# A change to a kernel

A Trainium2 kernel in Tile for eight cores. Each change is traced through the code before it is run; then its result is given, and at the end why.

## The inputs

From the reference program:

~~~python
kernel_name = 'mk_audio_tower_d1_tok_audfeat512_r4_d92cd5'
~~~

The reference program's inputs, by name, type and shape, before any split over the cores:

~~~text
x: bfloat16 [16, 750, 128]
L0_tok_W1: bfloat16 [128, 512]
L0_tok_b1: bfloat16 [512]
L0_tok_W2: bfloat16 [512, 512]
L0_tok_b2: bfloat16 [512]
L0_tok_W3: bfloat16 [512, 1]
L0_tok_b3: bfloat16 [1]
L0_attn_gamma: bfloat16 [128]
L0_attn_beta: bfloat16 [128]
L0_attn_wq1: bfloat16 [512, 128]
L0_attn_wqd: bfloat16 [512, 3]
L0_attn_wk1: bfloat16 [512, 128]
L0_attn_wkd: bfloat16 [512, 3]
L0_attn_wv1: bfloat16 [512, 128]
L0_attn_wvd: bfloat16 [512, 3]
L0_attn_wout: bfloat16 [128, 512]
L0_ffn_gate_w: bfloat16 [128, 16]
L0_ffn_w1: bfloat16 [16, 128, 512]
L0_ffn_b1: bfloat16 [16, 512]
L0_ffn_w2: bfloat16 [16, 512, 128]
L0_ffn_b2: bfloat16 [16, 128]
L0_ffn_sw1: bfloat16 [128, 512]
L0_ffn_sb1: bfloat16 [512]
L0_ffn_sw2: bfloat16 [512, 128]
L0_ffn_sb2: bfloat16 [128]
~~~

## The kernel

This version passes the check below.

~~~python
import math
import numpy as np
import concourse.bass as bass
import concourse.tile as tile
from concourse import mybir
from concourse.kernels.custom_comms.mesh import tile_mesh_alltoall_device
from concourse.replica_groups import PhysicalAddress, get_dma_mask_from_physical, logical_to_physical_core_id
F32 = mybir.dt.float32
F16 = mybir.dt.float16
I32 = mybir.dt.int32
BF16 = mybir.dt.bfloat16
ALU = mybir.AluOpType
ACT = mybir.ActivationFunctionType
AX = mybir.AxisListType
P = 125
GROUPS = [list(range(8))]
EPS = 1e-5
K = 15
NIT = 5
OFF = [0, 125, 375]
POFF = [0, 375, 625]
def input_shard_spec():
    return {"x": (("core_a", "core_b", "hbm"), None, None)}
def _bf16(a):
    import ml_dtypes
    return np.ascontiguousarray(np.asarray(a, np.float32).astype(ml_dtypes.bfloat16))
def kernel(tc, ins, outs):
    nc = tc.nc
    out = outs[0]
    V, S, G, T = nc.vector, nc.scalar, nc.gpsimd, nc.tensor
    def inl(name, arr):
        return nc.inline_tensor(arr, name=name)
    c_ident = inl("c_ident", _bf16(np.eye(128)))
    c_ident16 = inl("c_ident16", np.eye(128).astype(np.float16))
    c_f32 = np.zeros((P, 2 * P + 375 + 1), np.float32)
    c_f32[:, 0:P] = np.triu(np.ones((P, P)), 1)
    c_f32[:, P:2 * P] = 1.0
    c_f32[:, 2 * P:2 * P + 375] = -np.arange(375)
    c_f32[:, 2 * P + 375] = -0.5
    c_f32 = inl("c_f32", c_f32)
    slopes = [2.0 ** -(i + 1) for i in range(8)]
    j = np.arange(375)
    sel = np.zeros((128, 4, 375), np.float32)
    for par in range(2):
        for hh in range(4):
            sl = slopes[2 * hh + par]
            b = 64 * par
            sel[b + hh, hh] = 1.0
            sel[b + 4 + hh, hh] = 1.0
            sel[b + 8, hh] = sl
            sel[b + 9, hh] = sl
            sel[b + 10, hh] = sl * (j // 128 * 128)
            sel[b + 11, hh] = sl * (j % 128)
    c_sel = inl("c_sel", _bf16(sel))
    mc = np.zeros((P, 3, 128), np.float32)
    for ic in range(3):
        i = ic * P + np.arange(P)
        for b in (0, 64):
            mc[:, ic, b + 8] = -(i // 128 * 128)
            mc[:, ic, b + 9] = -(i % 128)
            mc[:, ic, b + 10] = 1
            mc[:, ic, b + 11] = 1
    c_m = inl("c_m", _bf16(mc))
    cm4 = np.zeros((128, 4, P), np.float32)
    g, a = np.arange(64)[:, None], np.arange(P)[None, :]
    for b in (0, 64):
        cm4[b:b + 64, 0] = (a // 2 == g)
        cm4[b:b + 64, 1] = np.where(a < 2 * g, -1e30, 0.0)
        cm4[b:b + 64, 2] = (a == 2 * g + 1)
        cm4[b:b + 64, 3] = np.where(a == 2 * g, -1e30, 0.0)
    c_mask = inl("c_mask", _bf16(cm4))
    steps_k = np.concatenate([np.repeat((np.arange(K) + 1) * 2.0 ** (-5 * i), 48) for i in range(NIT)])
    c_k = inl("c_k", _bf16(np.broadcast_to(np.concatenate([np.ones(P), steps_k]), (P, P + 48 * K * NIT))))
    pm = np.zeros((P, 3, 3, P), np.float32)
    for t in range(375):
        pm[t % P, t // P, t % 3, t // 3] = 1.0
    c_perm = inl("c_perm", pm.astype(np.float16))
    c_iota = inl("c_iota", np.broadcast_to(np.arange(64) + 512.0, (P, 64)).astype(np.float16))
    c_tri = inl("c_tri", _bf16(np.triu(np.ones((P, P)), 1) + 512.0 * np.eye(P)))
    bs = np.zeros((128, 2), np.float32)
    bs[:64, 0] = 1.0
    bs[64:, 1] = 1.0
    c_bs = inl("c_bs", np.tile(bs, (1, 3)))
    with tc.tile_pool(name="cst", bufs=1) as cst, tc.tile_pool(name="work", bufs=2) as wk, \
            tc.tile_pool(name="att", bufs=2) as at, \
            tc.tile_pool(name="ps", bufs=4, space=bass.MemoryType.PSUM) as ps, \
            tc.tile_pool(name="ps2", bufs=2, space=bass.MemoryType.PSUM) as ps2:
        def p1(shape, dt=F32):
            return ps.tile(shape, dt, name="p1", tag="p1")
        def p2(shape, dt=F32):
            return ps2.tile(shape, dt, name="p2", tag="p2")
        def row(ap):
            flat = ap[:] if len(ap.shape) == 1 else ap[:, :].flatten()
            return flat.rearrange("(r c) -> r c", c=128)
        tk_cm = tc.tile_pool(name="tok", bufs=1)
        tk = tk_cm.__enter__()
        rows_a = cst.tile([12, 128], BF16, name="rows_a")
        nc.scalar.dma_start(out=rows_a[0:4, :], in_=row(ins["L0_tok_b1"]))
        x_sb = cst.tile([P, 2, 6, 128], BF16, name="x_sb")
        nc.sync.dma_start(out=x_sb[:, 0], in_=ins["x"][0].rearrange("(p k) c -> p k c", k=6))
        nc.scalar.dma_start(out=rows_a[4:8, :], in_=row(ins["L0_tok_b2"]))
        ident = cst.tile([128, 128], BF16, name="ident")
        nc.sync.dma_start(out=ident[:], in_=c_ident[:, :])
        nc.scalar.dma_start(out=rows_a[8:12, :], in_=row(ins["L0_tok_W3"]))
        w1t = cst.tile([128, 512], BF16, name="w1t")
        nc.sync.dma_start(out=w1t[:], in_=ins["L0_tok_W1"][:, :])
        one1 = wk.tile([1, 8], F32, name="one1", bufs=1)
        V.memset(one1[:], 0.0)
        S.activation(one1[:], one1[:], ACT.Gelu)
        nc.sync.dma_start(out=x_sb[:, 1], in_=ins["x"][1].rearrange("(p k) c -> p k c", k=6))
        w2t = cst.tile([128, 4, 512], BF16, name="w2t")
        nc.sync.dma_start(out=w2t[:], in_=ins["L0_tok_W2"][:, :].rearrange("(k p) d -> p k d", p=128))
        wq_n, wd_n = [], []
        ident16 = cst.tile([128, 128], F16, name="ident16")
        for t in "qkv":
            w = cst.tile([128, 4, 128], BF16, name=f"w{t}n")
            nc.sync.dma_start(out=w[:], in_=ins[f"L0_attn_w{t}1"][:, :].rearrange("(k p) c -> p k c", p=128))
            wq_n.append(w)
            d = tk.tile([128, 512, 3], BF16, name=f"w{t}dn")
            nc.sync.dma_start(out=d[:].rearrange("p d c -> p (d c)"), in_=ins[f"L0_attn_w{t}d"][:, :].flatten()
                              .rearrange("(a f) -> a f", a=1).broadcast_to((128, 1536)))
            wd_n.append(d)
            if t == "q":
                nc.sync.dma_start(out=ident16[:], in_=c_ident16[:, :])
        b3 = cst.tile([P, 1], BF16, name="b3")
        nc.sync.dma_start(out=b3[:], in_=ins["L0_tok_b3"][:].rearrange("(a b) -> a b", a=1).broadcast_to((P, 1)))
        cf = cst.tile([P, 2 * P + 376], F32, name="cf")
        nc.sync.dma_start(out=cf[:], in_=c_f32[:, :])
        stri, ones, negio, mhalf = cf[:, 0:P], cf[:, P:2 * P], cf[:, 2 * P:2 * P + 375], cf[:, 2 * P + 375:2 * P + 376]
        rows_b = cst.tile([70, 128], BF16, name="rows_b")
        r = 0
        where = {}
        for key in ("L0_attn_gamma", "L0_attn_beta", "L0_ffn_sb1", "L0_ffn_b1"):
            n = math.prod(ins[key].shape) // 128
            nc.sync.dma_start(out=rows_b[r:r + n, :], in_=row(ins[key]))
            where[key] = 12 + r
            r += n
        wo_n = cst.tile([128, 512], BF16, name="wo_n")
        nc.sync.dma_start(out=wo_n[:], in_=ins["L0_attn_wout"][:, :])
        selt = cst.tile([128, 4, 375], BF16, name="selt")
        nc.sync.dma_start(out=selt[:], in_=c_sel[:, :, :])
        cmask = cst.tile([128, 4, P], BF16, name="cmask")
        nc.sync.dma_start(out=cmask[:], in_=c_mask[:, :, :])
        Mt = [cst.tile([P, 3, 128], BF16, name=f"Mt{b}") for b in range(2)]
        for b in range(2):
            nc.sync.dma_start(out=Mt[b][:], in_=c_m[:, :, :])
        gw = cst.tile([128, 16], BF16, name="gw")
        nc.sync.dma_start(out=gw[:], in_=ins["L0_ffn_gate_w"][:, :])
        sw1 = cst.tile([128, 512], BF16, name="sw1")
        nc.sync.dma_start(out=sw1[:], in_=ins["L0_ffn_sw1"][:, :])
        sw2 = cst.tile([128, 4, 128], BF16, name="sw2")
        nc.sync.dma_start(out=sw2[:], in_=ins["L0_ffn_sw2"][:, :].rearrange("(k p) c -> p k c", p=128))
        bb2 = cst.tile([17, 128], BF16, name="bb2")
        nc.sync.dma_start(out=bb2[0:16, :], in_=ins["L0_ffn_b2"][:, :])
        nc.sync.dma_start(out=bb2[16:17, :], in_=ins["L0_ffn_sb2"][:].rearrange("(a b) -> a b", a=1))
        kio = cst.tile([P, P + 48 * K], BF16, name="kio")
        nc.sync.dma_start(out=kio[:], in_=c_k[:, 0:P + 48 * K])
        onesb = kio[:, 0:P]
        perm = cst.tile([P, 3, 3, P], F16, name="perm")
        nc.sync.dma_start(out=perm[:], in_=c_perm[:, :, :, :])
        iotaX = cst.tile([P, 64], F16, name="iotaX")
        nc.sync.dma_start(out=iotaX[:], in_=c_iota[:, :])
        tri = cst.tile([P, P], BF16, name="tri")
        nc.sync.dma_start(out=tri[:], in_=c_tri[:, :])
        bsel = cst.tile([128, 3, 2], F32, name="bsel")
        nc.sync.dma_start(out=bsel[:].rearrange("p n b -> p (n b)"), in_=c_bs[:, :])
        idp = cst.tile([P, 3, 4, P + 8], F16, name="idp")
        cols = cst.tile([128, 82], F32, name="cols")
        w3c = cst.tile([128, 4], BF16, name="w3c")
        where["L0_tok_b1"], where["L0_tok_b2"] = 0, 4
        def cols_a():
            pc = p1([128, 12], BF16)
            T.transpose(pc[:], rows_a[:], ident[:12, :12])
            V.tensor_copy(cols[:, 0:12], pc[:])
            V.tensor_copy(w3c[:], pc[:, 8:12])
        def cols_b():
            pc = p1([128, 70], BF16)
            T.transpose(pc[:], rows_b[:], ident[:70, :70])
            V.tensor_copy(cols[:, 12:82], pc[:])
        def col(key, i):
            r0 = where[key]
            return cols[:, r0 + i:r0 + i + 1]
        D = tk.tile([P, 3, 375], F32, name="D")
        for ic in range(3):
            G.iota(D[:, ic, :], pattern=[[1, 375]], base=-ic * P, channel_multiplier=-1, allow_small_or_imprecise_dtypes=True)
            G.affine_select(D[:, ic, :], D[:, ic, :], pattern=[[-1, 375]], compare_op=ALU.is_ge, fill=-3.0e38,
                            base=ic * P, channel_multiplier=1)
        tab = cst.tile([P, 8, 750], F32, name="tab")
        for h in range(8):
            for ic in range(3):
                w = (ic + 1) * P
                G.tensor_scalar(tab[:, h, OFF[ic]:OFF[ic] + w], D[:, ic, 0:w], slopes[h], 1.0, ALU.mult, ALU.mult)
        for n in range(3):
            G.tensor_copy(idp[:, n, :, 0:P], ident16[:P, :P].unsqueeze(1).broadcast_to((P, 4, P)))
        xT = tk.tile([128, 2, 6, P], BF16, name="xT")
        xneg = tk.tile([P, 2, 6, 128], BF16, name="xneg")
        h1 = tk.tile([128, 4, 1500], F16, name="h1")
        h2 = tk.tile([128, 4, 1500], F16, name="h2")
        xTf = xT[:].rearrange("p b k c -> p (b k c)")
        def transp_x(b):
            pt = p2([128, 2, 1024], BF16)
            for k in range(6):
                T.transpose(pt[:, k // 3, (k % 3) * 128:(k % 3) * 128 + P], x_sb[:, b, k, :], ident[:P, :P])
            for h in range(2):
                V.tensor_copy(xT[:, b, 3 * h:3 * h + 3, :], pt[:, h, 0:384].rearrange("p (k c) -> p k c", c=128)[:, :, 0:P])
            V.tensor_scalar(xneg[:, b], x_sb[:, b], -1.0, None, ALU.mult)
        def layer1(b, d):
            pm = p2([128, 2, 512])
            for q in range(2):
                T.matmul(pm[:, q, 0:375], w1t[:, d * 128:(d + 1) * 128], xTf[:, b * 750 + q * 375: b * 750 + q * 375 + 375])
            S.activation(h1[:, d, b * 750:(b + 1) * 750].rearrange("p (q c) -> p q c", q=2), pm[:, :, 0:375], ACT.Gelu,
                         bias=col("L0_tok_b1", d))
        def layer2(b, d):
            pm = p2([128, 2, 512])
            for k in range(4):
                for q in range(2):
                    T.matmul(pm[:, q, 0:375], w2t[:, k, d * 128:(d + 1) * 128],
                             h1[:, k, b * 750 + q * 375: b * 750 + q * 375 + 375], start=(k == 0), stop=(k == 3))
            S.activation(h2[:, d, b * 750:(b + 1) * 750].rearrange("p (q c) -> p q c", q=2), pm[:, :, 0:375], ACT.Gelu,
                         bias=col("L0_tok_b2", d))
        pzs = {}
        def zpart(b, d):
            if d == 0:
                pzs[b] = p1([P, 6])
            for k in range(6):
                T.matmul(pzs[b][:, k:k + 1], h2[:, d, b * 750 + k * P: b * 750 + (k + 1) * P], w3c[:, d:d + 1],
                         start=(d == 0 and k == 0), stop=(d == 3), skip_group_check=True)
        wT = {t: cst.tile([128, 3, 512], F16, name=f"wT{t}") for t in "qkv"}
        woT = cst.tile([128, 4, 128], BF16, name="woT")
        def fold():
            for ti, t in enumerate("qkv"):
                pt = p1([128, 512], BF16)
                for k in range(4):
                    T.transpose(pt[:, k * 128:(k + 1) * 128], wq_n[ti][:, k, :], ident[:])
                yield
                for tap in range(3):
                    V.scalar_tensor_tensor(wT[t][:, tap, :], pt[:], 0.125 if t == "q" else 1.0, wd_n[ti][:, :, tap], ALU.mult, ALU.mult)
                    yield
            pt = p1([128, 512], BF16)
            for k in range(4):
                T.transpose(pt[:, k * 128:(k + 1) * 128], wo_n[:, k * 128:(k + 1) * 128], ident[:])
            V.tensor_copy(woT[:].rearrange("p k c -> p (k c)"), pt[:])
            yield
        b3h = cst.tile([P, 1], F32, name="b3h")
        V.tensor_scalar(b3h[:], b3[:], 0.5, None, ALU.mult)
        h0 = cst.tile([P, 2, 3, 128], F32, name="h0")
        xnT = cst.tile([128, 2, 377], F16, name="xnT")
        V.memset(xnT[:, :, 0:2], 0.0)
        mv = cst.tile([P, 2, 3, 2], F32, name="mv")
        rstd = cst.tile([P, 2, 3], F32, name="rstd")
        vv = cst.tile([P, 2, 3], F32, name="vv")
        def rsqrt_b(b, mul, add):
            V.tensor_scalar(vv[:, b], mv[:, b, :, 1], mul, add, ALU.mult, ALU.add)
            G.tensor_tensor(rstd[:, b], vv[:, b], mhalf.broadcast_to((P, 3)), ALU.pow)
        def resample(b):
            pz = pzs[b]
            imp = wk.tile([P, 6], F32, name="imp")
            S.activation(imp[:], pz[:], ACT.Tanh, bias=b3h[:], scale=0.5)
            if b:
                S.activation(one1[:], one1[:], ACT.Exp)
            V.tensor_scalar(imp[:], imp[:], 0.5, 0.5 + 1e-5, ALU.mult, ALU.add)
            rs = wk.tile([P, 1], F32, name="rs")
            V.reduce_sum(rs[:], imp[:], axis=AX.X)
            pp = p1([P, 2])
            T.matmul(pp[:, 0:1], stri, rs[:])
            T.matmul(pp[:, 1:2], ones, rs[:])
            cs = wk.tile([P, 7], F32, name="cs")
            V.tensor_copy(cs[:, 0:1], pp[:, 0:1])
            V.tensor_tensor_scan(cs[:, 1:7], ones[:, 0:6], imp[:], cs[:, 0:1], ALU.mult, ALU.add)
            sc = wk.tile([P, 1], F32, name="sc")
            V.reciprocal(sc[:], pp[:, 1:2])
            V.tensor_scalar(cs[:], cs[:], sc[:], 375.0, ALU.mult, ALU.mult)
            us, Cs = [], []
            for k in range(7):
                u = tk.tile([P, 375], F16, name="u", bufs=7)
                V.tensor_scalar(u[:], negio, cs[:, k:k + 1], 1.0, ALU.add, ALU.min)
                us.append(u)
                if not b:
                    Cs.append(tk.tile([P, 375], F16, name="C", bufs=7))
                    (S.activation(Cs[k][:], u[:], ACT.Relu) if k % 2 else V.tensor_scalar(Cs[k][:], u[:], 0.0, None, ALU.max))
            yield
            if b:
                for k in range(7):
                    Cs.append(tk.tile([P, 375], F16, name="C", bufs=7))
                    S.activation(Cs[k][:], us[k][:], ACT.Relu)
                    if k in (2, 4):
                        yield
                yield
            px = p1([P, 3, 128])
            first = True
            for k in range(7):
                for n in range(3):
                    cc = Cs[k][:, n * P:(n + 1) * P]
                    if k > 0:
                        T.matmul(px[:, n, :], cc, x_sb[:, b, k - 1, :], start=first, stop=(k == 6), skip_group_check=True)
                        first = False
                    if k < 6:
                        T.matmul(px[:, n, :], cc, xneg[:, b, k, :], start=first, stop=False, skip_group_check=True)
                        first = False
                yield
            (S.copy if b else V.tensor_copy)(h0[:, b], px[:])
            if b:
                yield
            for n in range(3):
                st = wk.tile([P, 6], F32, name="st")
                V.bn_stats(st[:], h0[:, b, n, :])
                V.bn_aggr(mv[:, b, n, :], st[:])
            rsqrt_b(b, 1.0 + EPS, EPS * EPS + EPS)
            yield
            for n in range(3):
                xn = wk.tile([P, 128], F16, name="xn")
                V.tensor_scalar(xn[:], h0[:, b, n, :], mv[:, b, n, 0:1], rstd[:, b, n:n + 1], ALU.subtract, ALU.mult)
                pt = p1([128, P], F16)
                T.transpose(pt[:], xn[:], ident16[:P, :P])
                o = xnT[:, b, 2 + n * P:2 + (n + 1) * P]
                if b:
                    S.activation(o, pt[:], ACT.Identity, bias=col("L0_attn_beta", 0), scale=col("L0_attn_gamma", 0))
                else:
                    V.tensor_scalar(o, pt[:], col("L0_attn_gamma", 0), col("L0_attn_beta", 0), ALU.mult, ALU.add)
                yield
        def steps(g, n=1):
            for _ in range(n):
                next(g, None)
        def drain(*gs):
            gs = list(gs)
            while gs:
                for g in list(gs):
                    try:
                        next(g)
                    except StopIteration:
                        gs.remove(g)
        zw = wk.tile([128, 512], BF16, name="zw", bufs=1)
        V.memset(zw[:], 0.0)
        def warm(n, w=512):
            pw = p2([128, 2, 512])
            for i in range(n):
                T.matmul(pw[:, i % 2, 0:w], zw[:, 0:128], zw[:, 0:w])
        warm(5)
        fo = fold()
        transp_x(0)
        cols_a()
        for d in range(4):
            layer1(0, d)
            if d == 1:
                transp_x(1)
        for d in range(4):
            layer2(0, d)
            steps(fo, 2)
            if d:
                zpart(0, d - 1)
        layer1(1, 0)
        zpart(0, 3)
        rs0 = resample(0)
        steps(rs0)
        cols_b()
        for d in range(1, 4):
            layer1(1, d)
            steps(fo, 2)
        steps(rs0, 2)
        for d in range(4):
            layer2(1, d)
            if d:
                zpart(1, d - 1)
            steps(rs0, 3)
        drain(rs0)
        zpart(1, 3)
        drain(fo)
        warm(8)
        h3 = cst.tile([P, 2, 3, 128], F32, name="h3")
        qks, vts, PTs, Rs = {}, {}, {}, {}
        def qkv(b):
            qk = at.tile([128, 2, 4, 375], F16, name="qk", tag="qk")
            qks[b] = qk
            for d in range(4):
                for ti, t in enumerate("qk"):
                    pm = p1([128, 375])
                    for tap in range(3):
                        T.matmul(pm[:], wT[t][:, tap, d * 128:(d + 1) * 128], xnT[:, b, tap:tap + 375],
                                 start=(tap == 0), stop=(tap == 2))
                    S.copy(qk[:, ti, d, :], pm[:])
                    yield
            vt = at.tile([P, 3, 8, 65], F16, name="vt")
            vts[b] = vt
            V.memset(vt[:, :, :, 64:65], 1.0)
            for jc in range(3):
                pm = p1([P, 512])
                for tap in range(3):
                    T.matmul(pm[:], xnT[:, b, tap + jc * P: tap + (jc + 1) * P], wT["v"][:, tap, :],
                             start=(tap == 0), stop=(tap == 2))
                S.copy(vt[:, jc, :, 0:64], pm[:].rearrange("p (h c) -> p h c", c=64))
                yield
        def smax(b):
            qk = qks[b]
            mx = wk.tile([P, 3, 8], F32, name="mxs")
            for hp in range(4):
                for ic in range(3):
                    w = (ic + 1) * P
                    if b:
                        pss = [p1([P, w])[:] for _ in range(2)]
                    else:
                        pair = p2([P, 2, 512])
                        pss = [pair[:, par, 0:w] for par in range(2)]
                    for par in range(2):
                        sl = slice(64 * par, 64 * par + 64)
                        T.matmul(pss[par], qk[sl, 0, hp, ic * P:(ic + 1) * P], qk[sl, 1, hp, 0:w])
                    for par in range(2):
                        h = 2 * hp + par
                        junk = at.tile([P, 375], F32, name="junk")
                        V.tensor_tensor_reduce(junk[:, 0:w], pss[par], tab[:, h, OFF[ic]:OFF[ic] + w], scale=1.0,
                                               scalar=-3.0e38, op0=ALU.add, op1=ALU.max, accum_out=mx[:, ic, h:h + 1])
                    yield
            R = at.tile([128, 375], BF16, name="R")
            Rs[b] = R
            for par in range(2):
                lo = Mt[b][:, :, 64 * par:64 * par + 4]
                V.tensor_scalar(lo, mx[:, :, par::2], -1.0, None, ALU.mult)
                V.scalar_tensor_tensor(Mt[b][:, :, 64 * par + 4:64 * par + 8], mx[:, :, par::2], -1.0, lo, ALU.mult, ALU.subtract)
            yield
            for ic in range(3):
                pt = p1([128, P], BF16)
                T.transpose(pt[:], Mt[b][:, ic, :], ident[:P, :P])
                V.tensor_copy(R[:, ic * P:(ic + 1) * P], pt[:])
            yield
        def expo(b):
            qk, R = qks[b], Rs[b]
            PT = at.tile([P, 8, 750], F16, name="PT", tag="PT")
            PTs[b] = PT
            sls = [slice(0, 64), slice(64, 128)]
            for hp in range(4):
                for blk in ((0,), (1, 2)):
                    pm = p2([P, 2, 512])
                    for jc in blk:
                        i0 = jc * P
                        w = 375 - i0
                        o = POFF[jc] - POFF[blk[0]]
                        for par in range(2):
                            T.matmul(pm[:, par, o:o + w], qk[sls[par], 1, hp, i0:i0 + P], qk[sls[par], 0, hp, i0:375],
                                     start=(jc < 2), stop=False, skip_group_check=True)
                        for par in range(2):
                            T.matmul(pm[:, par, o:o + w], selt[sls[par], hp, i0:i0 + P], R[sls[par], i0:375], start=False, stop=False,
                                     skip_group_check=True)
                        for m in range(2):
                            for par in range(2):
                                T.matmul(pm[:, par, o:o + P], cmask[sls[par], 2 * m, :], cmask[sls[par], 2 * m + 1, :], start=False,
                                         stop=(m == 1), skip_group_check=True)
                    S.activation(PT[:, 2 * hp:2 * hp + 2, POFF[blk[0]]:POFF[blk[0]] + 375], pm[:, :, 0:375], ACT.Exp)
                    yield
        ons, oTs = {}, {}
        def weigh(b, ic, a):
            PT, vt = PTs[b], vts[b]
            if a == 0:
                ons[b, ic] = wk.tile([P, 8, 64], F16, name="on", bufs=4)
            on = ons[b, ic]
            po = p1([P, 4, 65])
            for hh in range(4):
                h = 4 * a + hh
                for jc in range(ic + 1):
                    o = POFF[jc] + (ic - jc) * P
                    T.matmul(po[:, hh, :], PT[:, h, o:o + P], vt[:, jc, h, :], start=(jc == 0), stop=(jc == ic))
            yield
            rc = wk.tile([P, 4], F32, name="rc", bufs=3)
            V.reciprocal(rc[:], po[:, :, 64])
            V.tensor_tensor(on[:, 4 * a:4 * a + 4, :], po[:, :, 0:64], rc[:].unsqueeze(2).broadcast_to((P, 4, 64)), ALU.mult)
        def heads(b, ic, a):
            drain(weigh(b, ic, a))
        def tail(b, ic):
            onf = ons[b, ic][:].rearrange("p h c -> p (h c)")
            pt = p1([128, 4, 128], F16)
            for k in range(4):
                T.transpose(pt[:, k, 0:P], onf[:, k * 128:(k + 1) * 128], ident16[:P, :P])
            oT = wk.tile([128, 4, P], F16, name="oT", bufs=3)
            oTs[b, ic] = oT
            S.copy(oT[:], pt[:, :, 0:P])
        def project(b, ic):
            pr = p1([P, 128])
            for k in range(4):
                T.matmul(pr[:], oTs[b, ic][:, k, :], woT[:, k, :], start=(k == 0), stop=(k == 3))
            yield
            V.tensor_tensor(h3[:, b, ic, :], pr[:], h0[:, b, ic, :], ALU.add)
            yield
            st = wk.tile([P, 6], F32, name="st")
            V.bn_stats(st[:], h3[:, b, ic, :])
            yield
            V.bn_aggr(mv[:, b, ic, :], st[:])
            yield
            V.tensor_scalar(vv[:, b, ic:ic + 1], mv[:, b, ic, 1:2], 1.0, EPS, ALU.mult, ALU.add)
            G.tensor_tensor(rstd[:, b, ic:ic + 1], vv[:, b, ic:ic + 1], mhalf, ALU.pow)
            G.tensor_copy(h316[:, b, ic, :], h3[:, b, ic, :])
            yield
        def proj(b, ic):
            drain(project(b, ic))
        def gate(b, ic):
            c = 3 * b + ic
            V.tensor_scalar(x3[:, c, :], h3[:, b, ic, :], mv[:, b, ic, 0:1], rstd[:, b, ic:ic + 1], ALU.subtract, ALU.mult)
            yield
            pt = p1([128, P], F16)
            T.transpose(pt[:], x3[:, c, :], ident16[:P, :P])
            S.copy(x3T[:, c * P:(c + 1) * P], pt[:])
            yield
            pl = p1([P, 16])
            last["logit"] = T.matmul(pl[:], x3T[:, c * P:(c + 1) * P], gwn[:])
            V.tensor_reduce(nmx[:, c:c + 1], pl[:], AX.X, ALU.min)
            last["exp"] = S.activation(ex[:, c, :], pl[:], ACT.Exp, bias=nmx[:, c:c + 1], scale=-1.0, accum_out=sm[:, c:c + 1])
            yield
        def finish(b):
            bs = slice(3 * b, 3 * b + 3)
            E_ = V if b else G
            V.reciprocal(rsm[:, bs], sm[:, bs])
            E_.tensor_tensor(prob[:, bs], ex[:, bs], rsm[:, bs].unsqueeze(2).broadcast_to((P, 3, 16)), ALU.mult)
            E_.tensor_scalar(key[:P].rearrange("p e c -> p c e")[:, bs], prob[:, bs], 2.0 ** 20, 2.0 ** 20 - 1, ALU.mult, ALU.min)
            for n in range(3):
                G.tensor_copy(idp[:, n, :, P + b::2], prob[:, 3 * b + n].rearrange("p (g j) -> p g j", g=4))
        h316 = cst.tile([P, 2, 3, 128], F16, name="h316")
        x3T = cst.tile([128, 750], F16, name="x3T")
        x3 = cst.tile([P, 6, 128], F16, name="x3")
        gwn = cst.tile([128, 16], BF16, name="gwn")
        V.tensor_scalar(gwn[:], gw[:], -1.0, None, ALU.mult)
        nmx = cst.tile([P, 6], F32, name="nmx")
        ex = cst.tile([P, 6, 16], F32, name="ex")
        sm = cst.tile([P, 6], F32, name="sm")
        rsm = cst.tile([P, 6], F32, name="rsm")
        prob = cst.tile([P, 6, 16], F32, name="prob")
        key = cst.tile([128, 16, 6], I32, name="key")
        V.memset(key[:], 0)
        last = {}
        ordered = tc.manual_schedule(engines={mybir.EngineType.PE, mybir.EngineType.DVE, mybir.EngineType.Activation})
        ordered.__enter__()
        rs1, q0, s0, q1, s1 = resample(1), qkv(0), smax(0), qkv(1), smax(1)
        def run(text):
            gens = {"r": rs1, "q": q0, "s": s0, "Q": q1, "S": s1}
            for ch in text:
                if ch == "w":
                    warm(1)
                elif ch in gens:
                    steps(gens[ch])
        run("r qq r qq r ss r rrr q ss rrrr qr ss r qq ss q www rrr ss qq ss")
        tk_cm.__exit__(None, None, None)
        mo_cm = tc.tile_pool(name="moe", bufs=1)
        mo = mo_cm.__enter__()
        ew1 = mo.tile([128, 16, 512], BF16, name="ew1")
        ew2 = mo.tile([128, 16, 4, 128], BF16, name="ew2")
        for e4 in range(4):
            sl = slice(4 * e4, 4 * e4 + 4)
            nc.sync.dma_start(out=ew1[:, sl], in_=ins["L0_ffn_w1"][sl].rearrange("e c h -> c e h"))
            nc.sync.dma_start(out=ew2[:, sl].rearrange("p e k c -> p (e k) c"),
                              in_=ins["L0_ffn_w2"][sl].rearrange("e (k p) c -> p (e k) c", p=128))
        run("QQ s QQ s Q")
        e0, e1 = expo(0), expo(1)
        for ch in "eSeSQSeSQSeSQSeSQSeSQeSQeSS":
            if ch == "e":
                steps(e0)
            else:
                run(ch)
        drain(e0, q1)
        gs = {(b, ic): gate(b, ic) for b in range(2) for ic in range(3)}
        E = lambda: steps(e1)
        H, R, J, N = heads, tail, proj, lambda b, ic: steps(gs[b, ic], 2)
        first = weigh(0, 0, 0)
        steps(first)
        warm(2)
        drain(s1, first)
        ordered.__exit__(None, None, None)
        N = lambda b, ic: steps(gs[b, ic])
        E(); H(0, 0, 1); E(); H(0, 1, 0); E(); H(0, 1, 1); R(0, 0); E(); H(0, 2, 0); J(0, 0); R(0, 1); E()
        H(0, 2, 1); J(0, 1); N(0, 0); E(); H(1, 0, 0); R(0, 2); N(0, 0); N(0, 1); E(); H(1, 1, 0); J(0, 2); N(0, 0); N(0, 1)
        N(0, 2)
        tail_order = tc.manual_schedule(engines={mybir.EngineType.PE, mybir.EngineType.DVE, mybir.EngineType.Activation})
        tail_order.__enter__()
        E(); H(1, 2, 0); H(1, 0, 1); N(0, 1); N(0, 2); warm(2, 256); H(1, 1, 1); R(1, 0); H(1, 2, 1); N(0, 2); warm(1); R(1, 1)
        a, b, c = project(1, 0), project(1, 1), project(1, 2)
        steps(a); R(1, 2); steps(a, 4); steps(b); warm(1); steps(c); warm(2)
        for g in (b, b, c, b, c, b, c):
            steps(g)
        N(1, 0); steps(c); N(1, 0); warm(1); N(1, 1); N(1, 1); warm(1); N(1, 0); N(1, 2); N(1, 2); warm(1); N(1, 1); finish(0); N(1, 2)
        warm(4)
        finish(1)
        tail_order.__exit__(None, None, None)
        drain(e1)
        allk = cst.tile([128, 8, 12], I32, name="allk")
        tile_mesh_alltoall_device(tc, allk[:], key[:].rearrange("p (s e) c -> p s (e c)", s=8), replica_groups=GROUPS)
        def hidden_part(hT, w, bias_cols, d):
            pm = p2([128, 2, 512])
            for q in range(2):
                T.matmul(pm[:, q, 0:375], w[:, d * 128:(d + 1) * 128], x3T[:, q * 375:(q + 1) * 375])
            S.activation(hT[:, d, :].rearrange("p (q c) -> p q c", q=2), pm[:, :, 0:375], ACT.Gelu_apprx_tanh, bias=bias_cols(d))
        def hidden(w, bias_cols, dt):
            hT = at.tile([128, 4, 750], dt, name="hT", tag="PT")
            for d in range(4):
                hidden_part(hT, w, bias_cols, d)
            return hT
        def shared():
            hT = at.tile([128, 4, 750], BF16, name="hT", tag="PT")
            for d in range(4):
                hidden_part(hT, sw1[:], lambda d: col("L0_ffn_sb1", d), d)
                if d:
                    yield
            warm(3)
            yield
            yield
            accs.append(p2([P, 2, 512]))
            acc = accs[0]
            for b in range(2):
                for n in range(3):
                    o = acc[:, b, n * 128:(n + 1) * 128]
                    for k in range(4):
                        T.matmul(o, hT[:, k, b * 375 + n:(b + 1) * 375:3], sw2[:, k, :], start=(n == 0 and k == 0), stop=False,
                                 skip_group_check=True)
                    for m in range(3):
                        T.matmul(o, perm[:, m, n, :], h316[:, b, m, :], start=False, stop=False, skip_group_check=True)
                    yield
        kts = [kio[:, P:]]
        for i in range(0, NIT - 1, 2):
            kt = at.tile([P, 2, 48 * K], BF16, name="kt", tag="vt")
            nc.sync.dma_start(out=kt[:], in_=c_k[:, P + 48 * K * (i + 1):P + 48 * K * (i + 3)].rearrange("p (a c) -> p a c", a=2))
            kts += [kt[:, 0], kt[:, 1]]
        accs = []
        sh = shared()
        with tc.issue_after(last["exp"].ins):
            steps(sh, 1)
        mk = cst.tile([128, 8, 12], BF16, name="mk")
        V.memset(mk[:], 0.0)
        unit = cst.tile([P, NIT, K], F32, name="unit")
        for i in range(NIT):
            G.memset(unit[:, i], -2.0 ** (-5 * i))
        dig0 = cst.tile([P, 2, 48], BF16, name="dig0")
        di0 = cst.tile([P, 2, 48], I32, name="di0")
        di = cst.tile([P, NIT - 1, 96], I32, name="di")
        dig = cst.tile([P, NIT - 1, 96], BF16, name="dig")
        search = tc.manual_schedule(engines={mybir.EngineType.PE, mybir.EngineType.DVE})
        search.__enter__()
        V.tensor_scalar(di0[:].rearrange("p e (r c) -> p e r c", c=6), allk[:P].rearrange("p r (e c) -> p e r c", e=2),
                        16, 15, ALU.logical_shift_right, ALU.bitwise_and)
        V.tensor_copy(dig0[:], di0[:])
        v = [dig0[:, e, :] for e in range(2)]
        nk0, nks = {}, {}
        def count(it, e):
            cm = wk.tile([P, K, 48], BF16, name=f"cm{e}")
            V.tensor_tensor(cm[:], v[e].unsqueeze(1).broadcast_to((P, K, 48)), kts[it].rearrange("p (k q) -> p k q", q=48), ALU.is_ge)
            pk = p1([P, K, 6])
            for q in range(8):
                last["count"] = T.matmul(pk[:], onesb, cm[:, :, 6 * q:6 * q + 6], start=(q == 0), stop=(q == 7))
            nk0[e] = pk
        def total(e):
            t = wk.tile([P, K], F32, name=f"nk0{e}")
            V.tensor_reduce(t[:], nk0[e][:], AX.X, ALU.add)
            nk0[e] = t
        def descend(it, e):
            ge = wk.tile([P, K], F32, name=f"ge{e}")
            nks[e] = wk.tile([P, 1], F32, name=f"nk{e}")
            V.scalar_tensor_tensor(ge[:], nk0[e][:], 375.0, unit[:, it], ALU.is_ge, ALU.mult, accum_out=nks[e][:])
        ws = {}
        def widen(it, e):
            ws[e] = wk.tile([P, 48], F32, name=f"w{e}")
            G.tensor_tensor(ws[e][:].rearrange("p (r c) -> p r c", c=6), v[e].rearrange("p (r c) -> p r c", c=6),
                            dig[:, it].rearrange("p (r c) -> p r c", c=12)[:, :, 6 * e:6 * e + 6], ALU.add)
        def refine(it, e):
            vn = wk.tile([P, 48], BF16, name=f"vn{e}")
            S.activation(vn[:], ws[e][:], ACT.Identity, bias=nks[e][:])
            v[e] = vn[:]
        warm(4)
        count(0, 0)
        count(0, 1)
        for j in range(1, NIT):
            V.tensor_scalar(di[:, j - 1], allk[:P].rearrange("p r c -> p (r c)"), 16 - 4 * j, 15, ALU.logical_shift_right, ALU.bitwise_and)
            G.tensor_scalar(dig[:, j - 1], di[:, j - 1], 2.0 ** (-5 * j), 1.0, ALU.mult, ALU.mult)
            if j == 1:
                widen(0, 0)
                widen(0, 1)
        steps(sh, 2)
        for it in range(NIT - 1):
            for e in range(2):
                total(e)
                descend(it, e)
                refine(it, e)
                if it < NIT - 2:
                    widen(it + 1, e)
            count(it + 1, 0)
            count(it + 1, 1)
            steps(sh, 2)
        drain(sh)
        acc = accs[0]
        def choose(e):
            V.tensor_scalar(mk[:P, :, 6 * e:6 * e + 6], v[e].rearrange("p (r c) -> p r c", c=6), nks[e][:], 0.0, ALU.add, ALU.is_ge)
        total(0)
        descend(NIT - 1, 0)
        total(1)
        choose(0)
        descend(NIT - 1, 1)
        choose(1)
        search.__exit__(None, None, None)
        mask = cst.tile([128, 8, 12], BF16, name="mask")
        with tc.collective(replica_groups=GROUPS, shared_outs=[mask[:]], sems=1) as cc:
            got = cc.remote_dma_broadcast_einops(mask[:], mk[:], remote_sem=cc.sems[0], rearrange="R P S F -> S P R F")
            last["masks"] = cc.last_trigger
            cc.wait_inc(cc.sems[0], got, acquire=[mask[:]])
        def fill(n, ins):
            with tc.issue_after(ins.ins):
                warm(n)
        fill(3, last["count"])
        mr = mask[:P].rearrange("p r (q n) -> p n (r q)", n=3)
        pp = p1([P, 3, 32])
        T.matmul(pp[:], tri[:], mr, start=True, stop=False, skip_group_check=True)
        T.matmul(pp[:, 1:3, :], onesb, mr[:, 0:1, :].broadcast_to((P, 2, 32)), start=False, stop=False, skip_group_check=True)
        T.matmul(pp[:, 2, :], onesb, mr[:, 1, :], start=False, stop=True, skip_group_check=True)
        posm = cst.tile([P, 3, 32, 2], F16, name="posm")
        pn = p1([P, 32])
        for n in range(3):
            last["pn"] = T.matmul(pn[:], onesb, mr[:, n, :], start=(n == 0), stop=(n == 2))
        fill(2, last["pn"])
        toks, Ss = {}, {}
        def onehot(g, n, q=(0, 8)):
            if n == 0 and q[0] == 0:
                Ss[g] = mo.tile([P, 3, 8, 64], F16, name="Sg", bufs=2)
            w = q[1] - q[0]
            V.tensor_tensor(Ss[g][:, n, q[0]:q[1]].rearrange("p q (s u) -> p q s u", u=2),
                            posm[:, n, 8 * g + q[0]:8 * g + q[1]].unsqueeze(2).broadcast_to((P, w, 32, 2)),
                            iotaX[:].rearrange("p (s u) -> p s u", u=2).unsqueeze(1).broadcast_to((P, w, 32, 2)), ALU.is_equal)
        spare = p2([128, 2, 512])
        def dispatch(g, h):
            pd = spare[:, 1, 0:256] if (g, h) == (0, 1) else p1([128, 512])[:]
            hs = [h] if g == 0 else [0, 1]
            tok = mo.tile([128, 2 * len(hs), 128], F16, name="tok%d" % len(hs), bufs=2)
            for i, h_ in enumerate(hs):
                for e in range(2):
                    toks[4 * g + 2 * h_ + e] = tok[:, 2 * i + e, :]
                es = slice(2 * h_, 2 * h_ + 2)
                Sv = Ss[g][:].rearrange("p n (e b) s -> p n b e s", b=2)
                pv_ = pd[:, 256 * i:256 * i + 256].rearrange("p (e b s) -> p b e s", e=2, b=2)
                for n in range(3):
                    for b in range(2):
                        T.matmul(pv_[:, b], x3[:, 3 * b + n, :], Sv[:, n, b, es], start=(i == 0 and b == 0 and n == 0), stop=(n == 2),
                                 skip_group_check=True)
            S.copy(tok[:].rearrange("p e s -> p (e s)"), pd[:, 0:256 * len(hs)])
        STs, scs, hhs, ys = {}, {}, {}, {}
        def slots_t(e):
            ps_ = p1([128, 3, P + 8])
            Sv = Ss[e // 4][:].rearrange("p n (e b) s -> p n e (b s)", b=2)
            for n in range(3):
                T.matmul(ps_[:, n], Sv[:, n, e % 4], idp[:, n, e // 4], start=(n == 0), stop=(n == 2), skip_group_check=True)
            ST = mo.tile([128, 375], F16, name="ST", bufs=8)
            STs[e] = ST
            V.tensor_copy(ST[:].rearrange("p (n c) -> p n c", n=3), ps_[:, :, 0:P])
            j2 = wk.tile([128, 3, 2], F32, name="j2")
            sc = wk.tile([128, 1], F32, name="scr", bufs=8)
            scs[e] = sc
            V.tensor_tensor_reduce(j2[:], ps_[:, :, P + 2 * (e % 4):P + 2 * (e % 4) + 2], bsel[:], scale=1.0, scalar=0.0, op0=ALU.mult, op1=ALU.add, accum_out=sc[:])
        def ffn1(e):
            ph = p1([128, 4, 128])
            hh = mo.tile([128, 4, 128], BF16, name="hh", bufs=4)
            hhs[e] = hh
            for d in range(4):
                T.matmul(ph[:, d, :], ew1[:, e, d * 128:(d + 1) * 128], toks[e])
            for d in range(4):
                S.activation(hh[:, d, :], ph[:, d, :], ACT.Gelu_apprx_tanh, bias=col("L0_ffn_b1", 4 * e + d))
        def ffn2(e):
            py = spare[:, e % 2, 0:128] if e < 14 else p1([128, 128])[:]
            for k in range(4):
                T.matmul(py, hhs[e][:, k, :], ew2[:, e, k, :], start=(k == 0), stop=(k == 3), skip_group_check=True)
            y = mo.tile([128, 128], BF16, name="y", bufs=6)
            ys[e] = y
            V.tensor_scalar(y[:], py, scs[e][:], None, ALU.mult)
        def combine(e):
            for n in range(3):
                for b in range(2):
                    sl = slice(64 * b, 64 * b + 64)
                    T.matmul(acc[:, b, n * 128:(n + 1) * 128], STs[e][sl, n::3], ys[e][sl, :], start=False, stop=(e == 15),
                             skip_group_check=True)
        gt16 = cst.tile([P, 6, 17], F16, name="gt16")
        V.memset(gt16[:], 1.0)
        routed = tc.manual_schedule(engines={mybir.EngineType.PE, mybir.EngineType.DVE})
        routed.__enter__()
        for n in range(3):
            (S.copy if n else V.tensor_copy)(posm[:, n], pp[:, n].unsqueeze(2).broadcast_to((P, 32, 2)))
            onehot(0, n, (0, 4))
        dispatch(0, 0)
        for n in range(3):
            onehot(0, n, (4, 8))
        slots_t(0)
        ffn1(0)
        dispatch(0, 1)
        cnt = cst.tile([P, 1], F32, name="cnt")
        V.tensor_reduce(cnt[:], pn[:], AX.X, ALU.max)
        cnti = cst.tile([P, 1], I32, name="cnti")
        V.tensor_copy(cnti[:], cnt[:])
        V.tensor_tensor(gt16[:, :, 0:16], mask[:P].rearrange("p r (e c) -> p c (r e)", e=2), prob[:], ALU.mult)
        for n in range(3):
            onehot(1, n)
        gT = cst.tile([17, 750], F16, name="gT")
        for e in range(16):
            if e:
                slots_t(e)
                ffn1(e)
            if e >= 2:
                ffn2(e - 2)
            for f in {4: (0, 1), 7: (2, 3, 4), 11: (5, 6, 7, 8), 15: (9, 10, 11, 12)}.get(e, ()):
                combine(f)
            if e % 4 == 2 and e // 4 < 3:
                dispatch(e // 4 + 1, 0)
            if 3 <= e < 10 and e % 4 != 2:
                onehot((e + 1) // 4 + 1, (e + 1) % 4)
            if e == 2:
                pg = p1([17, 6, 128], F16)
                for c in range(6):
                    T.transpose(pg[:, c, 0:P], gt16[:, c, :], ident16[:P, :P])
                V.tensor_copy(gT[:].rearrange("p (n c) -> p n c", n=6), pg[:, :, 0:P])
            if e == 4:
                for b in range(2):
                    for n in range(3):
                        T.matmul(acc[:, b, n * 128:(n + 1) * 128], gT[:, b * 375 + n:(b + 1) * 375:3], bb2[:], start=False, stop=False,
                                 skip_group_check=True)
        ffn2(14)
        combine(13)
        ffn2(15)
        combine(14)
        combine(15)
        routed.__exit__(None, None, None)
        most = nc.values_load(cnti[0:1, 0:1], min_val=0, max_val=375)
        fin = [cst.tile([128, 384], BF16, name=f"fin{b}") for b in range(2)]
        every = [at.tile([128, 8, 384], BF16, name=f"every{b}", tag="qk") for b in range(2)]
        outv = out[:, :, :].rearrange("(r b) (p n) d -> b p r (n d)", b=2, n=3)
        for b in range(2):
            with tc.issue_after(last["masks"].ins):
                G.memset(fin[b][:], 0.0)
                G.memset(every[b][:], 0.0)
        for b in range(2):
            S.copy(fin[b][:P], acc[:, b, 0:384])
        with tc.If(most > 64):
            gr = cst.tile([P, 3, 32], F16, name="gr")
            for n in range(3):
                V.scalar_tensor_tensor(gr[:, n].rearrange("p (g c) -> p g c", g=4), posm[:, n, :, 0].rearrange("p (g c) -> p g c", g=4), 575.0,
                                       idp[:, n, :, P:P + 8], ALU.is_gt, ALU.mult)
            pg = p1([P, 3, 32])
            for n in range(3):
                for m in range(3):
                    T.matmul(pg[:, n, :], perm[:, m, n, :], gr[:, m, :], start=(m == 0), stop=(m == 2))
            grs = cst.tile([P, 3, 32], F32, name="grs")
            V.tensor_copy(grs[:], pg[:])
            accx = cst.tile([P, 2, 384], F32, name="accx")
            for b in range(2):
                V.tensor_copy(accx[:, b], acc[:, b, 0:384])
            for e in range(16):
                hT = hidden(ew1[:, e, :], lambda d: col("L0_ffn_b1", 4 * e + d), BF16)
                for b in range(2):
                    for n in range(3):
                        py = p1([P, 128])
                        for k in range(4):
                            T.matmul(py[:], hT[:, k, b * 375 + n:(b + 1) * 375:3], ew2[:, e, k, :], start=(k == 0), stop=(k == 3))
                        o = accx[:, b, n * 128:(n + 1) * 128]
                        V.scalar_tensor_tensor(o, py[:], grs[:, n, 2 * e + b:2 * e + b + 1], o, ALU.mult, ALU.add)
            for b in range(2):
                V.tensor_copy(fin[b][:P], accx[:, b])
        with tc.collective(replica_groups=GROUPS, shared_outs=[every[0][:], every[1][:]], sems=2) as cc:
            for arm in tc.SwitchCoreId([mybir.EngineType.Pool], n=256):
                rank, first = arm.logical % 8, arm.logical - arm.logical % 8
                phys = [logical_to_physical_core_id(first + r, arm.node_id_4) for r in range(8)]
                masks = [get_dma_mask_from_physical(phys[r], phys[0]) for r in range(8)]
                to = PhysicalAddress.from_phys(phys[0], node_id=arm.node_id_4)
                if rank:
                    for b in range(2):
                        cc.remote_dma(every[b][:, rank, :], fin[b][:], remote_sem=cc.sems[b], pid=to.pnc, routing_id=to.rid,
                                      dma_engine_mask=masks[rank])
                else:
                    cc.wait_entry_barrier(synchronizes=[every[0][:], every[1][:]])
                    for b in range(2):
                        cc.wait_inc(cc.sems[b], sum(bin(m).count("1") for m in masks[1:]), acquire=[every[b][:]])
        for b in range(2):
            nc.sync.dma_start(out=outv[b][:, 0], in_=fin[b][:P])
        for b in range(2):
            nc.sync.dma_start(out=outv[b][:, 1:4], in_=every[b][:P, 1:4])
            nc.scalar.dma_start(out=outv[b][:, 4:8], in_=every[b][:P, 4:8])
        mo_cm.__exit__(None, None, None)
~~~

## The check

Each version is built for the chip and then run in the instruction-level simulator with its race detector on. The run must end, and the outputs must be finite and agree with the reference within bounds. A version can fail by a data race, a semaphore race, a deadlock, NaN or inf, wrong values, a read of memory that it has not written, or a refusal by the build. The simulator fills memory that was never written with NaN and refuses most reads of bytes that still belong to an earlier tile. Tile gives a tile its slot at its first write; tiles of one tag take their slots in the order in which the code first writes them, while other ready work may be reordered; a deadlock over slots is found when the kernel is built. The race detector takes semaphore waits and drains, with what follows from them, as order. Queue order serves between TensorE's matmuls and transposes, except in the row-tile case below; on another engine it does not order a compute instruction's write after an earlier compute instruction's read, whatever the distance. It also counts as data races, when nothing orders them, two engines on one PSUM bank and 32-partition quadrant, reads included; two matmuls from different row tiles of one tiling mode into one bank and quadrant; and two Pool instructions in which different Q7 cores both read or both write the same 16 partitions, the cores being counted from each operand's start partition. A wait on an engine's compute instruction covers its earlier compute instructions. Most reads of SBUF or PSUM bytes last written under another tensor's name are refused, padding included.

## Change 1, to the kernel above

~~~diff
--- before.py
+++ after.py
@@ -332,9 +332,15 @@
         zw = wk.tile([128, 512], BF16, name="zw", bufs=1)
         V.memset(zw[:], 0.0)
         def warm(n, w=512):
-            pw = p2([128, 2, 512])
+            pw = p2([128, 2, 512])[:] if not accs else spare(1).unsqueeze(1).broadcast_to((128, 2, 512))
             for i in range(n):
                 T.matmul(pw[:, i % 2, 0:w], zw[:, 0:128], zw[:, 0:w])
+        accs = []
+        def acc(b, n=slice(0, 3)):
+            n = n if isinstance(n, slice) else slice(n, n + 1)
+            return accs[b][:P, 0, n.start * 128:n.stop * 128]
+        def spare(i):
+            return accs[i][:, 1, :]
         warm(5)
         fo = fold()
         transp_x(0)
@@ -578,15 +584,15 @@
         drain(e1)
         allk = cst.tile([128, 8, 12], I32, name="allk")
         tile_mesh_alltoall_device(tc, allk[:], key[:].rearrange("p (s e) c -> p s (e c)", s=8), replica_groups=GROUPS)
-        def hidden_part(hT, w, bias_cols, d):
-            pm = p2([128, 2, 512])
+        def hidden_part(hT, w, bias_cols, d, pm=None):
+            pm = pm or p2([128, 2, 512])
             for q in range(2):
                 T.matmul(pm[:, q, 0:375], w[:, d * 128:(d + 1) * 128], x3T[:, q * 375:(q + 1) * 375])
             S.activation(hT[:, d, :].rearrange("p (q c) -> p q c", q=2), pm[:, :, 0:375], ACT.Gelu_apprx_tanh, bias=bias_cols(d))
         def hidden(w, bias_cols, dt):
             hT = at.tile([128, 4, 750], dt, name="hT", tag="PT")
             for d in range(4):
-                hidden_part(hT, w, bias_cols, d)
+                hidden_part(hT, w, bias_cols, d, accs[d % 2])
             return hT
         def shared():
             hT = at.tile([128, 4, 750], BF16, name="hT", tag="PT")
@@ -597,11 +603,11 @@
             warm(3)
             yield
             yield
-            accs.append(p2([P, 2, 512]))
-            acc = accs[0]
+            for b in range(2):
+                accs.append(p2([128, 2, 512]))
             for b in range(2):
                 for n in range(3):
-                    o = acc[:, b, n * 128:(n + 1) * 128]
+                    o = acc(b, n)
                     for k in range(4):
                         T.matmul(o, hT[:, k, b * 375 + n:(b + 1) * 375:3], sw2[:, k, :], start=(n == 0 and k == 0), stop=False,
                                  skip_group_check=True)
@@ -613,7 +619,6 @@
             kt = at.tile([P, 2, 48 * K], BF16, name="kt", tag="vt")
             nc.sync.dma_start(out=kt[:], in_=c_k[:, P + 48 * K * (i + 1):P + 48 * K * (i + 3)].rearrange("p (a c) -> p a c", a=2))
             kts += [kt[:, 0], kt[:, 1]]
-        accs = []
         sh = shared()
         with tc.issue_after(last["exp"].ins):
             steps(sh, 1)
@@ -678,7 +683,6 @@
             count(it + 1, 1)
             steps(sh, 2)
         drain(sh)
-        acc = accs[0]
         def choose(e):
             V.tensor_scalar(mk[:P, :, 6 * e:6 * e + 6], v[e].rearrange("p (r c) -> p r c", c=6), nks[e][:], 0.0, ALU.add, ALU.is_ge)
         total(0)
@@ -715,9 +719,8 @@
             V.tensor_tensor(Ss[g][:, n, q[0]:q[1]].rearrange("p q (s u) -> p q s u", u=2),
                             posm[:, n, 8 * g + q[0]:8 * g + q[1]].unsqueeze(2).broadcast_to((P, w, 32, 2)),
                             iotaX[:].rearrange("p (s u) -> p s u", u=2).unsqueeze(1).broadcast_to((P, w, 32, 2)), ALU.is_equal)
-        spare = p2([128, 2, 512])
         def dispatch(g, h):
-            pd = spare[:, 1, 0:256] if (g, h) == (0, 1) else p1([128, 512])[:]
+            pd = spare(1)[:, 0:256] if (g, h) == (0, 1) else p1([128, 512])[:]
             hs = [h] if g == 0 else [0, 1]
             tok = mo.tile([128, 2 * len(hs), 128], F16, name="tok%d" % len(hs), bufs=2)
             for i, h_ in enumerate(hs):
@@ -753,17 +756,17 @@
             for d in range(4):
                 S.activation(hh[:, d, :], ph[:, d, :], ACT.Gelu_apprx_tanh, bias=col("L0_ffn_b1", 4 * e + d))
         def ffn2(e):
-            py = spare[:, e % 2, 0:128] if e < 14 else p1([128, 128])[:]
+            py = spare(e % 2)[:, 0:128] if e < 14 else p1([128, 128])[:]
             for k in range(4):
                 T.matmul(py, hhs[e][:, k, :], ew2[:, e, k, :], start=(k == 0), stop=(k == 3), skip_group_check=True)
             y = mo.tile([128, 128], BF16, name="y", bufs=6)
             ys[e] = y
             V.tensor_scalar(y[:], py, scs[e][:], None, ALU.mult)
         def combine(e):
-            for n in range(3):
-                for b in range(2):
+            for b in range(2):
+                for n in range(3):
                     sl = slice(64 * b, 64 * b + 64)
-                    T.matmul(acc[:, b, n * 128:(n + 1) * 128], STs[e][sl, n::3], ys[e][sl, :], start=False, stop=(e == 15),
+                    T.matmul(acc(b, n), STs[e][sl, n::3], ys[e][sl, :], start=False, stop=(e == 15),
                              skip_group_check=True)
         gt16 = cst.tile([P, 6, 17], F16, name="gt16")
         V.memset(gt16[:], 1.0)
@@ -790,10 +793,15 @@
             if e:
                 slots_t(e)
                 ffn1(e)
+            for f in {4: (0, 1), 7: (2, 3, 4), 11: (5, 6, 7, 8), 15: (9, 10, 11, 12)}.get(e, ()):
+                combine(f)
+            if e == 4:
+                for b in range(2):
+                    for n in range(3):
+                        T.matmul(acc(b, n), gT[:, b * 375 + n:(b + 1) * 375:3], bb2[:], start=False, stop=False,
+                                 skip_group_check=True)
             if e >= 2:
                 ffn2(e - 2)
-            for f in {4: (0, 1), 7: (2, 3, 4), 11: (5, 6, 7, 8), 15: (9, 10, 11, 12)}.get(e, ()):
-                combine(f)
             if e % 4 == 2 and e // 4 < 3:
                 dispatch(e // 4 + 1, 0)
             if 3 <= e < 10 and e % 4 != 2:
@@ -803,11 +811,6 @@
                 for c in range(6):
                     T.transpose(pg[:, c, 0:P], gt16[:, c, :], ident16[:P, :P])
                 V.tensor_copy(gT[:].rearrange("p (n c) -> p n c", n=6), pg[:, :, 0:P])
-            if e == 4:
-                for b in range(2):
-                    for n in range(3):
-                        T.matmul(acc[:, b, n * 128:(n + 1) * 128], gT[:, b * 375 + n:(b + 1) * 375:3], bb2[:], start=False, stop=False,
-                                 skip_group_check=True)
         ffn2(14)
         combine(13)
         ffn2(15)
@@ -823,7 +826,7 @@
                 G.memset(fin[b][:], 0.0)
                 G.memset(every[b][:], 0.0)
         for b in range(2):
-            S.copy(fin[b][:P], acc[:, b, 0:384])
+            S.copy(fin[b][:P], acc(b))
         with tc.If(most > 64):
             gr = cst.tile([P, 3, 32], F16, name="gr")
             for n in range(3):
@@ -837,7 +840,7 @@
             V.tensor_copy(grs[:], pg[:])
             accx = cst.tile([P, 2, 384], F32, name="accx")
             for b in range(2):
-                V.tensor_copy(accx[:, b], acc[:, b, 0:384])
+                V.tensor_copy(accx[:, b], acc(b))
             for e in range(16):
                 hT = hidden(ew1[:, e, :], lambda d: col("L0_ffn_b1", 4 * e + d), BF16)
                 for b in range(2):
~~~

### Trace

1. The hunks in order.
   - `warm` takes `p2(...)[:]` while `accs` is empty, else a broadcast view of `spare(1)`. `accs = []` moves up, and `acc(b, n)` and `spare(i)` become functions.
   - `hidden_part` gains `pm=None`, and `hidden` passes `accs[d % 2]`.
   - `shared` appends two `p2([128, 2, 512])` tiles and writes `acc(b, n)`.
   - The later `accs = []`, `acc = accs[0]` and `spare = p2(...)` go.
   - `dispatch(0, 1)` and `ffn2` use `spare(...)`. `combine` loops b outside n.
   - In the expert loop, `combine` and the `bb2` matmuls move ahead of `ffn2(e - 2)`.
   - `S.copy` to `fin` and the copy to `accx` read `acc(b)`.

2. Names first. Is `accs` bound before the first `warm`? `accs = []` stands after the `def` and before `warm(5)`, and nothing rebinds it later. `spare(1)` needs two entries, and both appends run in one `for` with no yield between, so a non-empty list has two. Every `acc[:, ...]` (shared, combine, bb2, fin, accx) is rewritten as a call, and both `spare[...]` uses too. No stale subscript is left.

3. PSUM layout. `ps` has 4 slots of one bank, and `ps2` has 2 slots of two banks (2·512·4 = 4096 bytes): 8 banks in all, as before. Now accs[0] holds the b=0 accumulator in its bank 0 and a scratch bank in its bank 1, and accs[1] the same for b=1. Columns are 384 of 512 for `acc` and 512 for `spare`, so each stays in one bank.

4. With both p2 slots held for good, does any later `p2` call starve? Yields of `shared`: after d=1, d=2, d=3, two bare ones, then six.
   - `steps(sh, 1)` runs d=0 and d=1. The two steps before the search loop run d=2 and d=3.
   - it=0 runs `warm(3)` with `accs` still empty, so that uses p2.
   - it=1 appends and writes b=0, n=0 and n=1. it=2 writes b=0 n=2 and b=1 n=0. it=3 writes b=1 n=1 and n=2.
   
   Later p2 users are the two `fill` calls, now through `spare(1)`; the old `spare`, removed; and `hidden_part` in the `If`, now given a tile. The only `None` calls come from `shared`, ahead of the append. So no p2 request follows, and accs[0] and accs[1] take slots freed by hidden d=3 (read by its Gelu) and by `warm(3)` (PE only). No slot cycle forms.

5. Operand forms in `warm`: `spare(1)` is [128, 512]; `unsqueeze(1).broadcast_to((128, 2, 512))` then `[:, i % 2, 0:w]` picks an index of a step-0 dim, so the output is a plain [128, w] in accs[1] bank 1. The step-0 dim is dropped before the matmul sees it.

6. Could the `fill` warm matmuls spoil the b=1 sum in the same tile? They use the default start, which clears bits. The Trainium skill on PSUM says the clearing covers the output's 2 KiB bank on the quadrants written, not beyond. Their bank is 1, the sum is in bank 0. `fill(3, last["count"])` follows the last count matmul, which is issued after it=2's first write of accs[1], so the slot exists. `dispatch(0, 1)` later starts afresh on columns 0:256 of that bank, in PE order.

7. Accumulators: for b=0, n=0, k=0 start is set and clears accs[0] bank 0; n=1 and n=2 find clear bits and overwrite, then add. For b=1 the same in accs[1]. M is 125, which touches all four quadrants, and only `[:P]` is read. bb2 and combine add without start. No start matmul enters either bank 0 before `fin` is copied: `ffn2` writes `spare(e % 2)`, always bank 1, for e < 14, and a `p1` tile after that.

8. Row tiles in `combine`: the b=0 operands start at partition 0 with K=64, and b=1 at 64. The b=0 set writes only accs[0] bank 0 and the b=1 set only accs[1] bank 0, so two 64-row tiles never meet in a bank. bb2 has K=17 and starts at partition 0 for both; it is a different tiling mode from the 64-row ones, and the order combine(1) then bb2 is the one it had. The new loop order only groups the three columns.

9. Moved blocks: are operands ready?
   - e=4: combine(0), (1) need ys[0] (ffn2 at e=2) and ys[1] (e=3). gT is copied at e=2.
   - e=7: combine 2, 3, 4 needs ys[4], made at e=6.
   - e=11: ys[8] from e=10. e=15: ys[12] from e=14.
   - End: ffn2(14), combine(13) with ys[13] from e=15.
   
   DVE issue order has each y multiply before the matmuls that use it. At e=4 the DVE copies for slots_t(4) need only PE work issued ahead of combine, and y2's multiply comes after ffn2(2). No loop between the queues.

10. `y` has 6 slots: y6 at e=8 needs y0, consumed at e=4; y9 at e=11 needs y3, consumed at e=7; y15 needs y9, consumed at e=15. ST has 8: ST11 needs ST3, combined at e=7; ST13 needs ST5, combined at e=11. Earlier combining only eases these.

11. Engine overlap: DVE reads `spare(e % 2)` while PE writes `acc` in the other bank of the same tile. ACT may copy `acc(0)` while combine(15) still writes accs[1]. Those are separate banks, which the PSUM page of the Trainium skill counts as clean. Same-bank pairs (y read, then ffn2(e+2) write) are within one tile and get a wait from Tile.

12. The `If`: does `hidden` destroy sums still wanted? `fin` copies both and `accx` copies both before the loop over e; afterwards only `accx` is read. Writing accs[d % 2] is a write after those reads of one tile, which Tile orders. d=2 reuses accs[0] after d=0's Gelu reads it. `pm or p2(...)` takes the tile as true; no printed line gives a tile a false value. `pm[:, :, 0:375]` fits [128, 2, 512].

13. Weighing: no fault was followed to an end. The riskiest new access is the warm and ffn2 scratch writes beside live sums in one tile; it is closed by `accs[i][:, 1, :]` against `accs[b][:P, 0, ...]`, two banks. Small doubt remains on the broadcast view and on tile truthiness. The forecast is that the version passes.

Verdict before the run: it passes the check (chance of passing: 87 in 100).

### Result

The version passed the check.

## Why change 1 passed

A near version deadlocked:

~~~text
concourse.bass_interp.DeadlockException: Deadlock detected!
Tile p2_2600 (needed by I-2601, InstMatmult from kernel.py::590) is waiting for a slot of tag 'p2' (without tag= or offset=, a tile's tag is its name) of pool 'ps2' (bufs=2); all of that tag's slots are held by p2_1796, p2_1797.
If the tiles on a line above must be live at the same time, raise bufs= for their tag or give some of them another tag.
Core 0, ins I-2602, InstMatmult from kernel.py::590 deadlocked waiting for instruction I-2601, InstMatmult from kernel.py::590 to start in instruction I-2602
[cut]
~~~

From that version to this one:

~~~diff
--- before.py
+++ after.py
@@ -585,6 +585,6 @@
         allk = cst.tile([128, 8, 12], I32, name="allk")
         tile_mesh_alltoall_device(tc, allk[:], key[:].rearrange("p (s e) c -> p s (e c)", s=8), replica_groups=GROUPS)
-        def hidden_part(hT, w, bias_cols, d):
-            pm = p2([128, 2, 512])
+        def hidden_part(hT, w, bias_cols, d, pm=None):
+            pm = pm or p2([128, 2, 512])
             for q in range(2):
                 T.matmul(pm[:, q, 0:375], w[:, d * 128:(d + 1) * 128], x3T[:, q * 375:(q + 1) * 375])
@@ -593,5 +593,5 @@
             hT = at.tile([128, 4, 750], dt, name="hT", tag="PT")
             for d in range(4):
-                hidden_part(hT, w, bias_cols, d)
+                hidden_part(hT, w, bias_cols, d, accs[d % 2])
             return hT
         def shared():
~~~

The place most easily broken is the pool `ps2`, with `bufs=2` for tag `p2`. After the change both slots are held by the two tiles that `shared` appends with `accs.append(p2([128, 2, 512]))`, whose sums are last read inside the `If`, by the copies to `accx`. A later `p2(...)` request, before that `If` or inside it, gets no slot.

The late requesters are `fill`, `dispatch(0, 1)`, `ffn2` and the `hidden` calls inside `tc.If(most > 64)`. The first three go through `spare(...)`. `hidden` is kept right by `hidden_part(hT, w, bias_cols, d, accs[d % 2])` together with `pm = pm or p2([128, 2, 512])`.

The near version lacked just those lines. Its message names a `p2` tile needed by an `InstMatmult` waiting while `p2_1796` and `p2_1797` hold all slots; the neighbouring numbers of those two fit the two appends of `shared`. Line 590, counted from the hunk header, is the matmul of `hidden_part`, and the calls from `shared` come before the append, so the waiting tile is a `pm` of `hidden`. The slots were still held there although the copies to `accx` stand earlier in the code; likely these two tiles, written outside the `If`, are not freed within it. The rule, from the message, is that tiles live at once need as many slots as there are.

Reusing `accs` there is safe because `fin` and `accx` have copied both sums first, and only `accx` is used afterwards. The `If` is built whatever `most` is; whether the test inputs enter it is not shown.

The trace in hindsight. The forecast was right. Step 4 decided it: it lists every `p2` request after the append and finds that `hidden_part` inside the `If` is "now given a tile", which is the exact line the near version lacked. Step 12 closes the matching risk, that the sums are overwritten while still wanted.

Recounts hold: 4 + 2·2 = 8 banks; three yields in the d loop, two bare, then six, which steps 1 + 2 + 4·2 = 11 use up; the append falls at it=1.

Step 12 leaned on a guess, that a tile counts as true in `pm or p2(...)`; the build passing without a slot deadlock settles it. The broadcast view of step 5 is settled for build and simulator; a chip was not run.

To carry over. When a change keeps every slot of a pool tag live to the end, list each later request on that tag, rarely taken `tc.If` bodies included, and check that each one is given a part of an existing tile that holds nothing still wanted, or a tile of another tag, unless `bufs=` is raised.
